# A change to a kernel

A Trainium2 kernel in Tile. Each change is traced through the code before it is run; then its result is given, and at the end why.

## The inputs

From the reference program:

~~~python
kernel_name = 'mk_recurrent_d1_jaxref_r4_d0d26a'
~~~

The reference program's inputs, by name, type and shape:

~~~text
L0_attn_x: float32 [16, 512, 256]
L0_attn_v_w: float32 [256, 256]
L0_attn_v_b: float32 [256]
L0_attn_out_w: float32 [256, 256]
L0_attn_out_b: float32 [256]
L0_attn_qmod_w: float32 [256, 16]
L0_attn_qmod_b: float32 [16]
L0_attn_kmod_w: float32 [256, 16]
L0_attn_kmod_b: float32 [16]
L0_attn_gate_w: float32 [256, 256]
L0_attn_gate_b: float32 [256]
L0_attn_mod_w: float32 [256, 128]
L0_attn_mod_b: float32 [128]
L0_attn_mod_basis: float32 [8, 16, 16]
L0_attn_freqs: float32 [16, 16, 8, 2]
L0_attn_amps: float32 [16, 16, 8]
L0_attn_phases: float32 [16, 16, 8]
L0_attn_cq_w: float32 [256, 128]
L0_attn_ck_w: float32 [256, 128]
L0_attn_ffn_w1: float32 [256, 1024]
L0_attn_ffn_b1: float32 [1024]
L0_attn_ffn_w2: float32 [1024, 256]
L0_attn_ffn_b2: float32 [256]
L0_attn_ln1_g: float32 [256]
L0_attn_ln1_b: float32 [256]
L0_attn_ln2_g: float32 [256]
L0_attn_ln2_b: float32 [256]
L0_ffn_w_gate: float32 [704, 256]
L0_ffn_w_up: float32 [704, 256]
L0_ffn_w_down: float32 [256, 704]
~~~

## The kernel

This version passes the check below. Parts that the changes do not touch are left out, as marked.

~~~python
import itertools
import math
from contextlib import ExitStack
import numpy as np
import concourse.bass as bass
import concourse.tile as tile
from concourse import mybir
from concourse.masks import make_identity
from concourse._compat import with_exitstack
F32 = mybir.dt.float32
I32 = mybir.dt.int32
F32R = mybir.dt.float32r
BF16 = mybir.dt.bfloat16
AF = mybir.ActivationFunctionType
ALU = mybir.AluOpType
AX = mybir.AxisListType
PSUM = bass.MemoryType.PSUM
DRAM = bass.MemoryType.DRAM
B, S, D = 16, 512, 256
H, M, W, R = 16, 16, 8, 8
HD = D // H
I_FF = 704
D_FF = 4 * D
ALPHA, MIX, STEP_A = 3.0, 0.15, 6.0
P = 128
NT = S // P
NC = D // P
CR = 8
SLOT = 32
VS = HD + 1
KS = 4 * CR + 4
KM = KS + 2
RV = 640
NEG = -1.0e30
LN_EPS = 1e-5
ROUND = 12582912.0
TURN = 6.283185
LEVEL = 6291456.0
EXPONENT = 0x7F800000
UNDER = 1.0 + 2.0**-22
@with_exitstack
def tile_block(ctx: ExitStack, tc: tile.TileContext, a: dict, pos: bass.AP, win: bass.AP, out: bass.AP):
    nc = tc.nc
    in_order = mybir.DependencyInfo(mybir.DependencyClass.NoSync, mybir.DependencyReason.DATA)
    class InOrder:
        def __init__(self, engine, fixed):
            self.engine, self.fixed, self.last = engine, fixed, None
        def follow(self, i):
            if self.fixed:
                if self.last is not None:
                    tc.add_manual_dep(i.ins, self.last.name, in_order, reason="order of an engine")
                self.last = i.ins
            return i
        def __getattr__(self, name):
            op = getattr(self.engine, name)
            return lambda *args, **kw: self.follow(op(*args, **kw))
    pe, dve, act = InOrder(nc.tensor, True), InOrder(nc.vector, False), InOrder(nc.scalar, False)
    def row_to_partitions(pool, src, n, name, eng=None):
        t = pool.tile([P, n], F32, name=name, tag=name)
        (eng or nc.sync).dma_start(out=t, in_=src.partition_broadcast(P))
        return t
    keep = ctx.enter_context(tc.tile_pool(name="keep", bufs=1))
    dram = ctx.enter_context(tc.tile_pool(name="scratch", bufs=1, space=DRAM))
    of_rows = keep.tile([P, B, 2, NT], F32, name="of_rows", tag="of_rows")
    rstd = [of_rows[:, b, 0, :] for b in range(B)]
    nmr = [of_rows[:, b, 1, :] for b in range(B)]
    ident = keep.tile([P, P], F32, name="ident", tag="ident")
    make_identity(nc, ident)
    mhalf = keep.tile([P, NT], F32, name="mhalf", tag="mhalf")
    nc.gpsimd.memset(mhalf, -0.5)
    rv = dram.tile([B, H, RV], F32, name="rv", tag="rv")
    sb = ctx.enter_context(tc.tile_pool(name="sb", bufs=1))
    ps_s = ctx.enter_context(tc.tile_pool(name="ps_s", bufs=1, space=PSUM))
    ps_c = ctx.enter_context(tc.tile_pool(name="ps_c", bufs=1, space=PSUM))
    ps = ctx.enter_context(tc.tile_pool(name="ps", bufs=5, space=PSUM))
    def load_x(b, t=None, by=nc.sync):
        if t is None:
            t = sb.tile([P, NT, D], F32, name=f"x_{b}", tag="x", bufs=2)
        by.dma_start(out=t, in_=a["x"][b].rearrange("(t p) d -> p t d", p=P))
        return t
    def statistics(mv, src):
        st = sb.tile([P, nc.vector.BN_STATS_DIM], F32, name="st", tag="st", bufs=2)
        dve.bn_stats(st, src)
        dve.bn_aggr(mv, st)
    def inverse_deviation(rs, var):
        nc.gpsimd.tensor_scalar(rs, var, LN_EPS, None, ALU.add)
        nc.gpsimd.tensor_tensor(rs, rs, mhalf[:, : rs.shape[1]], ALU.pow)
    def row_sums(b):
        return sb.tile([P, NT, 2], F32, name=f"mvx_{b}", tag="mvx", bufs=3)
    def statistics_of(b, x):
        mv = row_sums(b)
        for t in range(NT):
            statistics(mv[:, t, :], x[:, t, :])
        inverse_deviation(rstd[b], mv[:, :, 1])
        nc.gpsimd.tensor_scalar(nmr[b], mv[:, :, 0], -1.0, None, ALU.mult)
        nc.gpsimd.tensor_tensor(nmr[b], nmr[b], rstd[b], ALU.mult)
    def statistics_by_passes(b, x, junk):
        mv = row_sums(b)
# ... lines 99 to 108 left out
        nc.gpsimd.tensor_tensor(rstd[b], rstd[b], mhalf, ALU.pow)
        nc.gpsimd.tensor_tensor(nmr[b], mv[:, :, 0], rstd[b], ALU.mult)
        yield
    def layernorm(src, mean, rs, gain, bias):
        dve.scalar_tensor_tensor(src, src, mean, gain, ALU.subtract, ALU.mult)
        dve.scalar_tensor_tensor(src, src, rs, bias, ALU.mult, ALU.add)
    x_first = load_x(0)
    FR = 2 * 32 + H
    pos_sb = sb.tile([FR, S], F32, name="pos_sb", tag="ct0")
    fr = sb.tile([FR, M * W], F32, name="fr", tag="xqT")
    fr2 = sb.tile([H, M * W, 2], F32, name="fr2", tag="sl", bufs=2)
    dve.memset(pos_sb, 0.0)
    dve.memset(fr, 0.0)
    nc.sync.dma_start(out=fr2, in_=a["freqs"].rearrange("h m w c -> h (m w) c"))
    nc.sync.dma_start(out=fr[64:FR, :], in_=a["phases"].rearrange("h m w -> h (m w)"))
    for c in range(3):
        nc.sync.dma_start(out=pos_sb[32 * c : 32 * c + H, :], in_=pos[c].partition_broadcast(H))
    wq = keep.tile([P, NC, P], F32, name="wq", tag="wq")
    wk = keep.tile([P, NC, P], F32, name="wk", tag="wk")
    wm = keep.tile([P, NC, 2 * H], F32, name="wm", tag="wm")
    m_bias = keep.tile([P, 1], F32, name="m_bias", tag="m_bias")
    wv = keep.tile([P, NC, D], F32, name="wv", tag="wv")
    wo = keep.tile([P, NC, D], F32, name="wo", tag="wo")
    for w, name in ((wq, "cq_w"), (wk, "ck_w")):
        nc.scalar.dma_start(out=w, in_=a[name].rearrange("(c p) n -> p c n", p=P))
    for at, name in ((0, "qmod"), (H, "kmod")):
# ... lines 135 to 139 left out
    NF = D_FF // P
    w1 = keep.tile([P, NC, D_FF], F32, name="w1", tag="w1")
    w2 = keep.tile([P, NF, D], F32, name="w2", tag="w2")
    fb1 = keep.tile([P, NF], F32, name="fb1", tag="fb1")
    sums = keep.tile([P, P], F32R, name="sums", tag="sums")
    rows = keep.tile([P, 3, D], F32R, name="rows", tag="rows")
    NI = (I_FF + P - 1) // P
    wide = [keep.tile([P, NI * P], F32, name=f"wide{i}", tag=f"wide{i}") for i in range(2)]
    for t in wide:
        nc.gpsimd.memset(t[:, I_FF:], 0.0)
    wgT = keep.tile([P, NC, I_FF], F32, name="wgT", tag="wgT")
    wuT = keep.tile([P, NC, I_FF], F32, name="wuT", tag="wuT")
    wdT = keep.tile([P, NI, D], F32, name="wdT", tag="wdT")
    v_aug = [keep.tile([P, NT, H, VS], F32, name=f"va{i}", tag=f"va{i}") for i in range(2)]
    def fp4_stages(dst, src, n, width, eng=dve):
        nb = width // 16
        widest = 2 * D if width <= 2 * D else I_FF
        def temporary(name, columns):
            return sb.tile([P, widest // columns], F32, name=f"{name}{widest}", tag=f"{name}{widest}")[
                :n, : width // columns
            ]
        amax, scale, inv = (temporary(x, 16) for x in ("amax", "scale", "inv"))
        def blocks(t):
            return t.rearrange("p (n k) -> p n k", k=16)
        def per_block(t):
            return t.unsqueeze(2).to_broadcast([n, nb, 16])
        dve.tensor_reduce(amax, blocks(src), AX.X, ALU.max, apply_absolute_value=True)
        dve.tensor_scalar(inv, amax, UNDER / 6.0, UNDER * 1e-12, ALU.mult, ALU.max)
        dve.reciprocal(inv, inv)
        nc.gpsimd.tensor_tensor(blocks(dst), blocks(src), per_block(inv), ALU.mult)
        nc.gpsimd.tensor_scalar(scale, amax, 1.0 / 6.0, 1e-12, ALU.mult, ALU.max)
        yield
        m = sb.tile([P, I_FF], F32, name="m", tag="m")[:n, :width]
        dve.tensor_scalar(m.bitcast(I32), dst.bitcast(I32), EXPONENT, None, ALU.bitwise_and)
        dve.tensor_scalar(m, m, 1.0, LEVEL, ALU.max, ALU.mult)
        yield
        eng.tensor_tensor(dst, dst, m, ALU.add)
        yield
        eng.tensor_tensor(dst, dst, m, ALU.subtract)
        nc.gpsimd.tensor_tensor(blocks(dst), blocks(dst), per_block(scale), ALU.mult)
    def fp4(dst, src, n, width):
        for _ in fp4_stages(dst, src, n, width):
            pass
    def bank(name):
        return ps.tile([P, 512], F32, name=name, tag="mm")
    mm = pe.matmul
    def turn(dst, src, one=ident):
        pe.transpose(dst, src, one)
    mask = sb.tile([P, S], F32, name="mask", tag="mask")
    nc.gpsimd.memset(mask, 0.0)
    nc.gpsimd.affine_select(
        out=mask[:, S - P :], in_=mask[:, S - P :], pattern=[[-1, P]], compare_op=ALU.is_ge, fill=NEG,
        base=P - 1, channel_multiplier=-1,
    )
    q_d = [dram.tile([H, KS, S], F32, name=f"q_d{i}", tag=f"q_d{i}") for i in range(2)]
    k_d = [dram.tile([H, KM, S], F32, name=f"k_d{i}", tag=f"k_d{i}") for i in range(2)]
    units = sb.tile([2 * H, S], F32, name="units", tag="ct1")
    dve.memset(units, 1.0)
    own = 4 * CR
    for i in range(2):
        for image, at in ((q_d[i], own + 2), (k_d[i], own), (k_d[i], own + 4)):
            nc.sync.dma_start(out=image[:, at : at + 2, :], in_=units)
    cp = ps_c.tile([P, S], F32, name="cp", tag="cp")
    xns, vas, gates = {}, {}, {}
    later = []
    def caught_up():
        while later:
            later.pop(0)()
    BURSTS = (
        ((0, 0, 0),), ((1, 0, 0),), ((0, 1, 0), (0, 3, 384)), ((1, 1, 0), (1, 3, 384)), ((0, 2, 0), (1, 2, 256))
    )
    def biased(acc, i, lhs, rhs):
        mm(acc, sums, rows[:, i, :], start=True, stop=False)
        for c in range(len(lhs)):
            mm(acc, lhs[c], rhs[c], start=False, stop=(c == len(lhs) - 1))
    def rows_of(tiles, t):
        return tiles[t // 2][:, t % 2, :]
    def project(b, x):
        xns[b] = []
        for pair in range(2):
            xns[b].append(sb.tile([P, 2, D], F32, name=f"xn_{b}_{pair}", tag="xn", bufs=6))
# ... lines 221 to 225 left out
        xnT = sb.tile([P, NC, S], F32, name=f"xnT_{b}", tag="xnT")
# ... lines 227 to 235 left out
        def halves(name, tag):
            return tuple(
                sb.tile([P, S], F32R, name=f"{name}_{half}_{b}", tag=t, bufs=n)
                for half, t, n in (("hi", "hi", 2), ("lo", tag, 2 if tag == "lo" else 1))
            )
        def split(acc, hi, lo, flip, scale, bias, places):
            step = slice(None, None, -1) if flip else slice(None)
            if bias is None:
                act.activation(hi[:, step], acc, AF.Copy, scale=scale)
                op, by = ALU.mult, scale
            else:
                act.activation(hi[:, step], acc, AF.Identity, bias=bias)
                op, by = ALU.add, bias
            def rest():
                dve.scalar_tensor_tensor(lo[:, step], acc, by, hi[:, step].bitcast(F32), op, ALU.subtract)
                for half, to in zip((hi, lo), places):
                    for place in to:
                        nc.sync.dma_start(out=place, in_=half.bitcast(F32))
            later.append(rest)
# ... lines 255 to 258 left out
            def rest():
                dve.scalar_tensor_tensor(
                    lo[:, step], acc[:, :P], m_bias, hi[:, step].bitcast(F32), ALU.add, ALU.subtract
                )
                for t in range(NT):
                    to = (NT - 1 - t if flip else t) * P
                    nc.sync.dma_start(
                        out=image[:, at : at + 2, to : to + P],
                        in_=both[2 * H * t + p0 : 2 * H * t + p0 + H, :, :].bitcast(F32),
                    )
            later.append(rest)
        def projected(w, n):
            acc = bank(f"qk_{b}_{w.name}")
            for c in range(NC):
                mm(acc[:n], w[:, c, :], xnT[:, c, :], start=(c == 0), stop=(c == NC - 1))
            return acc
        qi, ki = q_d[b % 2], k_d[b % 2]
        def content(image, *which):
            return [image[:, CR * i : CR * (i + 1), :] for i in which]
# ... lines 278 to 290 left out
        ml = sb.tile([P, 4, P], F32R, name=f"ml_{b}", tag="lo", bufs=2)
        for i, p0, image, at, flip in ((0, 0, qi, own, True), (2, H, ki, own + 2, False)):
# ... lines 293 to 303 left out
    def operands(b, g):
        qs, ks = [], []
        for pair in range(2):
            qT = sb.tile([P, S], F32R, name=f"qT_{b}_{g}_{pair}", tag="qT", bufs=4)
            kT = sb.tile([P, S], F32R, name=f"kT_{b}_{g}_{pair}", tag="kT", bufs=4)
            for i in range(2):
                h = 4 * g + 2 * pair + i
                nc.sync.dma_start(out=qT[64 * i : 64 * i + KS, :].bitcast(F32), in_=q_d[b % 2][h])
                nc.sync.dma_start(out=kT[64 * i : 64 * i + KM, :].bitcast(F32), in_=k_d[b % 2][h])
            qs.append(qT)
            ks.append(kT)
        mx = sb.tile([P, 4, NT], F32, name=f"mx_{b}_{g}", tag="mx", bufs=2)
        return qs, ks, mx
    def scores(acc, burst, stationary, moving, rows_):
        for pair, block, at in burst:
            n = S - block * P
            for i in range(2):
                p0 = 64 * i
                mm(
                    acc[i][:, at : at + n],
                    stationary[pair][p0 : p0 + rows_, block * P : (block + 1) * P],
                    moving[pair][p0 : p0 + rows_, :n],
                    start=True,
                    stop=True,
                    skip_group_check=True,
                )
    def maxima(b, g, ops, k):
        qs, ks, mx = ops
        acc = [bank(f"ms_{b}_{g}_{k}_{i}") for i in range(2)]
        scores(acc, BURSTS[k], qs, ks, KS)
        for i in range(2):
            for pair, t, at in BURSTS[k]:
                n = S - t * P
                junk = sb.tile([P, S], BF16, name=f"junk_{b}_{g}_{pair}_{i}_{t}", tag="junk")
                dve.tensor_tensor_reduce(
                    junk[:, :n], acc[i][:, at : at + n], mask[:, S - n :], 1.0, -3.0e38, ALU.add, ALU.max,
                    mx[:, 2 * pair + i, t : t + 1],
                )
    def subtracted(b, g, ops):
        qs, ks, mx = ops
        n = 4 * NT
        mp = bank(f"mp_{b}_{g}")
        turn(mp[:n, :P], mx.rearrange("p h t -> p (h t)"))
        hi = sb.tile([n, P], F32R, name=f"mhi_{b}_{g}", tag="mhi")
        lo = sb.tile([n, P], F32R, name=f"mlo_{b}_{g}", tag="mlo")
        act.activation(hi, mp[:n, :P], AF.Copy, scale=-1.0)
        dve.scalar_tensor_tensor(lo, mp[:n, :P], -1.0, hi.bitcast(F32), ALU.mult, ALU.subtract)
        for pair in range(2):
            for i, half in enumerate((hi, lo)):
                nc.sync.dma_start(
                    out=qs[pair][KS + i :: 64, :].bitcast(F32).rearrange("h (t p) -> h t p", p=P),
                    in_=half[2 * pair * NT : 2 * (pair + 1) * NT, :].bitcast(F32),
                )
    def table_of(b, g):
        table = sb.tile([P, 4, S], F32, name=f"table_{b}_{g}", tag="table", bufs=2)
        line = rv[b, 4 * g, :]
        nc.sync.dma_start(out=table, in_=bass.AP(line.tensor, line.offset, [[1, P], [RV, 4], [1, S]]))
        return table
    def weights(b, g, ops, where, k):
        qs, ks, mx = ops
        burst = BURSTS[k]
        pairs = sorted({pair for pair, _, _ in burst})
        width = sum(S - j * P for pair, j, _ in burst if pair == pairs[0])
        first = (0, 0, 2, 2, 4)[k]
        if pairs[0] == 0:
            where[NT + first] = sb.tile(
                [P, 4, width], F32, name=f"pr_{b}_{g}_{first}", tag=f"pr{first // 2}", bufs=2 if first == 0 else 1
            )
        pr = where[NT + first]
        acc = ps_s.tile([P, 2, S], F32, name=f"ws_{b}_{g}_{k}", tag="ws")
        scores([acc[:, i, :] for i in range(2)], burst, ks, qs, KM)
        mine = slice(2 * pairs[0], 2 * pairs[-1] + 2)
        act.activation(
            pr[:, mine, :].rearrange("p (r i) n -> p r i n", i=2),
            acc[:, :, : width * len(pairs)].rearrange("p i (r n) -> p r i n", n=width),
            AF.Exp,
        )
        for pair, j, at in burst:
            if pair == pairs[0]:
                where[j] = pr[:, :, at : at + S - j * P]
    def tabled(where, table, k):
        heads = {pair for pair, _, _ in BURSTS[k]}
        mine = slice(2 * min(heads), 2 * max(heads) + 2)
        for j in sorted({j for _, j, _ in BURSTS[k]}):
            part = where[j][:, mine, :]
            nc.gpsimd.tensor_tensor(part, part, table[:, mine, j * P :], ALU.mult)
    def context(b, g, where):
        for j in range(NT):
            n = S - j * P
            for i in range(4):
                mm(
                    cp[SLOT * i : SLOT * i + VS, :n],
                    vas[b][:, j, 4 * g + i, :],
                    where[j][:, i, :],
                    start=(j == 0),
                    stop=(j == NT - 1),
                    skip_group_check=True,
                )
    def kept(b, g):
        ct = sb.tile([P, S], F32, name=f"ct_{b}_{g}", tag=f"ct{g}")
        act.copy(ct[:, ::-1], cp)
        cts.append(ct)
    def output(b, h, cts, half, mv):
        cTs = {}
        def normal(t):
            tp = bank(f"ctp_{b}_{t}").rearrange("p (h s) -> p h s", s=SLOT)
            for g in range(H // 4):
                turn(tp[:, 4 * g : 4 * g + 4, :].rearrange("p h s -> p (h s)"), cts[g][:, t * P : (t + 1) * P])
            rinv = sb.tile([P, H], F32, name=f"rinv_{b}_{t}", tag="rinv", bufs=2)
            dve.reciprocal(rinv, tp[:, :, HD])
            cx = sb.tile([P, H, HD], F32, name=f"cx_{b}_{t}", tag="cx", bufs=3)
            dve.tensor_tensor(cx, tp[:, :, 0:HD], rinv.unsqueeze(2).to_broadcast([P, H, HD]), ALU.mult)
            return cx.rearrange("p h d -> p (h d)")
        def turned(t, cx):
            t2 = bank(f"ct2_{b}_{t}")
            for c in range(NC):
                turn(t2[:, c * P : (c + 1) * P], cx[:, c * P : (c + 1) * P])
            cTs[t] = sb.tile([P, D], F32, name=f"cT_{b}_{t}", tag="cx", bufs=3)
            act.copy(cTs[t], t2[:, :D])
        def product(t):
            op = bank(f"op_{b}_{t}")
            cT = cTs[t]
            biased(op[:, :D], 1, [cT[:, c * P : (c + 1) * P] for c in range(NC)], [wo[:, c, :] for c in range(NC)])
            later.append(lambda: add(t, op))
        def add(t, op):
            dve.tensor_tensor(rows_of(h, t), op[:, :D], rows_of(h, t), ALU.add)
            statistics(mv[:, t, :], rows_of(h, t))
        first, second = 2 * half, 2 * half + 1
        cx = normal(first)
        yield 0.43
        cx2 = normal(second)
        yield 0.43
        turned(first, cx)
        yield 0.21
        turned(second, cx2)
        yield 0.21
        product(first)
        yield 0.96
        product(second)
        yield 0.96
    def normalised(b, h, half, mv):
        rs = sb.tile([P, 2], F32, name=f"rs1_{b}_{half}", tag="rs1")
        inverse_deviation(rs, mv[:, 2 * half : 2 * half + 2, 1])
        for i in range(2):
            t = 2 * half + i
            layernorm(rows_of(h, t), mv[:, t, 0:1], rs[:, i : i + 1], g1, b1)
            yield
    def turned_h(b, h, half):
        hT = sb.tile([P, NC, 2 * P], F32, name=f"hT_{b}_{half}", tag="hT")
        tp = bank(f"htp_{b}_{half}")
        for c in range(NC):
            for t in range(2):
                turn(tp[:, (2 * c + t) * P : (2 * c + t + 1) * P], rows_of(h, 2 * half + t)[:, c * P : (c + 1) * P])
        act.copy(hT.rearrange("p c t -> p (c t)"), tp)
        return hT
    def expand(b, half, hT):
        acts = []
        for f in range(NF):
            fp = bank(f"f1_{b}_{half}_{f}")
            for c in range(NC):
                mm(fp[:, : 2 * P], w1[:, c, f * P : (f + 1) * P], hT[:, c, :], start=(c == 0), stop=(c == NC - 1))
            acts.append(sb.tile([P, 2 * P], F32, name=f"act_{b}_{half}_{f}", tag="act", bufs=NF + 2))
            act.activation(acts[f], fp[:, : 2 * P], AF.Gelu, bias=fb1[:, f : f + 1])
        return acts
    def contract(b, h, half, acts, mv):
        def add(t, f2):
            dve.tensor_tensor(rows_of(h, t), f2[:, :D], rows_of(h, t), ALU.add)
            statistics(mv[:, t, :], rows_of(h, t))
        for t in range(2 * half, 2 * half + 2):
            f2 = bank(f"f2_{b}_{t}")
            at = (t % 2) * P
            mm(f2[:, :D], sums, rows[:, 2, :], start=True, stop=False)
            for f in range(NF):
                mm(f2[:, :D], acts[f][:, at : at + P], w2[:, f, :], start=False, stop=(f == NF - 1))
                if f == NF - 1:
                    later.append(lambda t=t, f2=f2: add(t, f2))
                if f % 2:
                    yield 0.88
    def finish(b, h, half, mv, gated):
        rs = sb.tile([P, 2], F32, name=f"rs2_{b}_{half}", tag="rs2")
        inverse_deviation(rs, mv[:, 2 * half : 2 * half + 2, 1])
        for i in range(2):
            t = 2 * half + i
            layernorm(rows_of(h, t), mv[:, t, 0:1], rs[:, i : i + 1], g2, b2)
            xr = sb.tile([P, D], F32, name=f"xr_{b}_{t}", tag="xr", bufs=1)
            nc.sync.dma_start(out=xr, in_=a["x"][b, t * P : (t + 1) * P, :])
            gt = gated[:, t, :]
            nc.gpsimd.tensor_tensor(gt, gt, rows_of(h, t), ALU.mult)
            nc.gpsimd.tensor_tensor(gt, gt, xr, ALU.add)
            nc.sync.dma_start(out=out[b, t * P : (t + 1) * P, :], in_=gt)
            yield
    HI = I_FF // 2
    def quantised(b, t):
        xq = sb.tile([P, 2, D], F32, name=f"xq_{b}_{t}", tag="xq", bufs=2)
        src = xns[b][t // 2].rearrange("p t d -> p (t d)")
        return xq, fp4_stages(xq.rearrange("p t d -> p (t d)"), src, P, 2 * D)
    def turned_x(b, t, xq):
        xq = xq[:, t % 2, :]
        tp = bank(f"xqtp_{b}_{t}")
        for c in range(NC):
            turn(tp[:, c * P : (c + 1) * P], xq[:, c * P : (c + 1) * P])
        xqTs[b, t] = sb.tile([P, D], F32, name=f"xqT_{b}_{t}", tag="xqT")
        act.copy(xqTs[b, t], tp[:, :D])
        yield 0.21
    def hidden(b, t, xqT):
        hid = wide[t % 2]
        def halves():
            for s in range(2):
                cut = slice(s * HI, (s + 1) * HI)
                if s == 1:
                    both = ps_s.tile([P, 2, S], F32, name=f"gu_{b}_{t}", tag="ws")
                    gp, up = both[:, 0, :], both[:, 1, :]
                else:
                    gp, up = bank(f"gp_{b}_{t}"), bank(f"up_{b}_{t}")
                for wT, acc in ((wgT, gp), (wuT, up)):
                    for c in range(NC):
                        mm(
                            acc[:, :HI],
                            xqT[:, c * P : (c + 1) * P],
                            wT[:, c, cut],
                            start=(c == 0),
                            stop=(c == NC - 1),
                        )
                sl = sb.tile([P, HI], F32, name=f"sl_{b}_{t}_{s}", tag="sl", bufs=2)
                act.activation(sl, gp[:, :HI], AF.Silu)
                dve.tensor_tensor(hid[:, cut], up[:, :HI], sl, ALU.mult)
                yield
        return hid, halves(), fp4_stages(hid[:, :I_FF], hid[:, :I_FF], P, I_FF, nc.gpsimd)
    def turned_hidden(b, t, hq):
        hqT = sb.tile([P, NI, P], F32, name=f"hqT_{b}_{t}", tag="hqT")
        for first, count in ((0, 4), (4, 2)):
            tp = bank(f"hqtp_{b}_{t}_{first}")
            for i in range(count):
                turn(tp[:, i * P : (i + 1) * P], hq[:, (first + i) * P : (first + i + 1) * P])
            act.copy(hqT[:, first : first + count, :].rearrange("p i t -> p (i t)"), tp[:, : count * P])
            hqTs[b, t] = hqT
            yield 0.43 if first == 0 else 0.21
    def gate(b, t, hqT):
        dp = bank(f"dp_{b}_{t}")
        for i in range(NI):
            mm(dp[:, :D], hqT[:, i, :], wdT[:, i, :], start=(i == 0), stop=(i == NI - 1))
        act.activation(gates[b][:, t, :], dp[:, :D], AF.Silu)
    def expect(function):
        act.activation(ready, mhalf[:, 0:1], function)
    FIRST_PLAN = (
        ("ccpd|ccpur|cdxr|cdr|cdr", "rrpp"),
        ("dddr|dcr|dcpr|dcrx|cyydd", "rrpp"),
        ("rp|px|rp|r|yy", "pp"),
        ("|px|t|yyt|tt", ""),
    )
    PLAN = ("cll|xcc|lly|ly|l", "llk|llxy|ly|lc|h", "ff|ff|fx|ffy|fyh", "ff|ff|fx|ffy|fy")
    def keeping(b, g):
        kept(b, g)
        yield 0.0
    def turning_h(b, half):
        turned_hs[half] = turned_h(b, xns[b], half)
        yield 0.43
    def take(pieces, count):
        yield from itertools.islice(pieces, count)
    amps_rows = sb.tile([H, M * W], F32, name="amps_rows", tag="mhi")
    nc.scalar.dma_start(out=amps_rows, in_=a["amps"].rearrange("h m w -> h (m w)"))
    def early(n, name):
        return sb.tile([P, D], F32, name=name, tag="act", bufs=NF + 2)[:n]
# ... lines 567 to 569 left out
    mb = sb.tile([P, 1], F32, name="mb", tag="mb")
    basis = sb.tile([P, M], F32, name="basis", tag="basis")
    window = sb.tile([P, S], F32, name="window", tag="hT")
    zeros = sb.tile([P, 2, RV - S], F32, name="zeros", tag="mlo")
# ... lines 574 to 576 left out
    plain = sb.tile([1, 3, D], F32, name="plain", tag="pr1")
    low = sb.tile([1, 3, D], F32R, name="low", tag="hqT")
    for i, name in enumerate(("v_b", "out_b", "ffn_b2")):
        nc.scalar.dma_start(out=plain[:, i, :], in_=a[name].rearrange("(o n) -> o n", o=1))
    dve.memset(rows.bitcast(F32), 0.0)
    dve.memset(sums.bitcast(F32), 1.0)
    statistics_of(0, x_first)
    act.copy(rows[0:1], plain)
    dve.tensor_tensor(low, plain, rows[0:1].bitcast(F32), ALU.subtract)
    nc.sync.dma_start(out=rows[1:2].bitcast(F32), in_=low.bitcast(F32))
    for t in v_aug:
        nc.gpsimd.memset(t, 1.0)
    pooled_first = sb.tile([P, NC], F32, name="pooled_first", tag="pooled_first")
    x_second = load_x(1)
    def raw_weights(name, parts):
        t = wide[int(name[-1]) % 2]
        for to, cut, src in parts:
            nc.sync.dma_start(out=t[to, cut], in_=src)
        return t
    every = slice(0, P)
    def gate_and_up_weights():
        last, half = 5 * P, I_FF - 5 * P
        both = ((a["w_gate"], wgT), (a["w_up"], wuT))
        def loaded(i):
            if i < 4:
                (src, wT), first = both[i % 2], i // 2 * 2
                parts = [(every, slice(k * D, (k + 1) * D), src[(first + k) * P : (first + k + 1) * P, :]) for k in range(2)]
                places = [(wT[:, :, first * P : (first + 2) * P], 0, 2 * P)]
            elif i == 4:
                parts = [(every, slice(k * D, (k + 1) * D), both[k][0][last - P : last, :]) for k in range(2)]
                places = [(both[k][1][:, :, last - P : last], k * P, P) for k in range(2)]
            else:
                parts = [(slice(k * half, (k + 1) * half), slice(0, D), both[k][0][last:, :]) for k in range(2)]
                places = [(both[k][1][:, :, last:], k * half, half) for k in range(2)]
            return i, raw_weights(f"raw_{i}", parts), D if i == 5 else 2 * D, places
        turning, coming = None, loaded(0)
# ... lines 613 to 623 left out
        yield 0.2
    def turn_weights(i, raw, width, places):
        tp = bank(f"wtp_{i}")
        rows_ = width // NC
        for k in range(width // D):
            for c in range(NC):
                turn(tp[:, c * rows_ + k * P : c * rows_ + (k + 1) * P], raw[:, k * D + c * P : k * D + (c + 1) * P])
        for to, at, n in places:
            act.copy(to, tp[:, :width].rearrange("p (c n) -> p c n", c=NC)[:, :, at : at + n])
# ... lines 633 to 635 left out
    for _ in take(beginning, 7):
        caught_up()
    ops = operands(0, 0)
    def banded(name, free, pattern, base, width):
        t = sb.tile([P] + free, F32, name=name, tag=name)
        nc.gpsimd.memset(t, 1.0)
        nc.gpsimd.affine_select(
            out=t, in_=t, pattern=pattern, compare_op=ALU.is_ge, fill=0.0, base=base, channel_multiplier=1
        )
        nc.gpsimd.affine_select(
            out=t, in_=t, pattern=[[-k, n] for k, n in pattern], compare_op=ALU.is_ge, fill=0.0,
            base=width - 1 - base, channel_multiplier=-1,
        )
        return t
# ... lines 650 to 661 left out
    own_rows = sb.tile([FR, H], F32, name="own_rows", tag="mdT")
    dve.memset(own_rows, 0.0)
    for c in range(3):
        at = slice(32 * c, 32 * c + H)
# ... lines 666 to 669 left out
    frs = sb.tile([FR, H, M * W], F32, name="frs", tag="pr0", bufs=2)
# ... lines 671 to 675 left out
    amp = sb.tile([P, H, 2 * M], F32, name="amp", tag="ct2")
# ... lines 677 to 686 left out
    def gate_tables(first, n, pT):
# ... lines 688 to 691 left out
        mdT = sb.tile([P, B], F32, name=f"mdT_{first}", tag="mdT")
# ... lines 693 to 700 left out
        mx = sb.tile([B, H], F32, name=f"gmx_{first}", tag="gmx")[:n]
# ... lines 702 to 704 left out
        sm = sb.tile([B, H], F32, name=f"gsm_{first}", tag="gsm")[:n]
# ... lines 706 to 714 left out
        dens = sb.tile([P, 2, S], F32, name=f"dens_{first}", tag="table", bufs=2)
# ... lines 716 to 736 left out
    pT_first = sb.tile([P, NC, 1], F32, name="pT_first", tag="pT_first")
    dve.tensor_scalar(pT_first[:, :, 0], pooled_first, 1.0 / S, None, ALU.mult)
    kernels = sb.tile([P, 2, S], F32, name="kernels", tag="gated", bufs=2)
    tables = gate_tables(0, 1, pT_first)
    next(gate_and_up)
    rests = {}
    for k in range(H // 2 + 1):
        if k < H // 2:
            rests[k] = sb.tile([P, 2, S], F32, name=f"rest{k}", tag="table", bufs=2)
            if k % 2:
                arg = ps_s.tile([P, 2, S], F32, name=f"arg{k}", tag="ws")
                places = [(arg, rests[k])]
                arg = [arg[:, e, :] for e in range(2)]
            else:
                arg = [bank(f"arg{k}_{e}") for e in range(2)]
                places = [(arg[e], rests[k][:, e, :]) for e in range(2)]
            for e in range(2):
                mm(arg[e], frs[:, 2 * k + e, :], pos_sb, start=True, stop=True)
            for src, rest in places:
                dve.tensor_scalar(rest, src, ROUND, None, ALU.add)
                dve.scalar_tensor_tensor(rest, rest, -ROUND, src, ALU.add, ALU.subtract)
        if k in (1, 3, 5):
            next(tables)
        if k in (2, 4, 6, 8):
            next(gate_and_up)
        if k > 0:
            k -= 1
            tag, bufs = (("pr1", 1), ("gated", 2))[k % 2]
            sines = sb.tile([P, 2, S], F32, name=f"sines{k}", tag=tag, bufs=bufs)
            act.activation(sines, rests[k], AF.Sin, scale=-TURN)
# ... lines 767 to 775 left out
    for _ in tables:
        pass
    for k in range(len(BURSTS)):
        maxima(0, 0, ops, k)
        next(beginning, None)
    subtracted(0, 0, ops)
    xq, stages = quantised(0, 0)
    for _ in stages:
        pass
    def down_weights(c):
        raw = wide[1]
        if c == 0:
            raw = sb.tile([P, NI * P], F32, name="raw_d", tag="hqT")
            nc.gpsimd.memset(raw[:, I_FF:], 0.0)
        nc.sync.dma_start(out=raw[:, :I_FF], in_=a["w_down"][c * P : (c + 1) * P, :])
        stages = fp4_stages(raw[:, :I_FF], raw[:, :I_FF], P, I_FF)
        for _ in range(3):
            next(stages)
            yield
        for _ in stages:
            pass
        yield
        for first, count in ((0, 4), (4, 2)):
# ... lines 799 to 808 left out
    b1 = row_to_partitions(keep, a["ln1_b"], D, "b1")
    g2 = row_to_partitions(keep, a["ln2_g"], D, "g2")
    b2 = row_to_partitions(keep, a["ln2_b"], D, "b2")
    nc.sync.dma_start(out=wo, in_=a["out_w"].rearrange("(c p) n -> p c n", p=P))
    pooled = early(B - 1, "pooled")
    seconds, pooled_rows = {}, [early(1, f"pooled_row{i}") for i in range(2)]
    def pool_of(b):
        acc = bank(f"pooled_{b}")
        for t in range(NT):
            mm(acc[:1, :D], rstd[b][:, t : t + 1], seconds[b][:, t, :], start=(t == 0), stop=(t == NT - 1))
        row = pooled_rows[b % 2]
        act.copy(row, acc[:1, :D])
        nc.sync.dma_start(out=pooled[b - 1 : b, :], in_=row)
    def load_ahead(b):
        place = None
        if b % 6 > 1:
            i = b % 6 - 2
            place = (w1, w2)[i // 2].rearrange("p c n -> p (c n)")[:, (i % 2) * NT * D : (i % 2 + 1) * NT * D]
            place = place.rearrange("p (t d) -> p t d", t=NT)
        seconds[b] = load_x(b, place, nc.sync if b < 7 else nc.scalar)
    def means():
        for b in range(1, B):
            pool_of(b)
            if b + 6 < B:
                load_ahead(b + 6)
            yield
    def gates_of_rest():
        shift = bank("shift")
        for t in range(NT):
            mm(shift[: B - 1, :1], of_rows[:, 1:, 1, t], sums[:, :1].bitcast(F32), start=(t == 0), stop=(t == NT - 1))
        dve.tensor_scalar(pooled, pooled, shift[: B - 1, :1], None, ALU.add)
        tp = bank("pooled_tp")
        for c in range(NC):
            turn(tp[:, c * B : c * B + B - 1], pooled[:, c * P : (c + 1) * P], ident[: B - 1, : B - 1])
        pT = sb.tile([P, NC, B - 1], F32, name="pT", tag="pT")
        act.activation(
            pT, tp[:, : NC * B].rearrange("p (c b) -> p c b", b=B)[:, :, : B - 1], AF.Copy, scale=1.0 / S
        )
        yield from gate_tables(1, B - 1, pT)
    seconds[1] = x_second
    for b in range(2, 7):
# ... lines 850 to 853 left out
    }
    def reading(letters):
        for letter in letters:
            b = reads.pop(0)
            if letter == "r":
                statistics_of(b, seconds[b])
                yield
            else:
                yield from statistics_by_passes(b, seconds[b], junk_row)
    reads = list(range(1, B))
    for _ in reading("RRRRRR"):
        pass
    for _ in range(2):
        next(first_hand["p"])
    first_hand["r"] = reading("RrrRrrrrr")
    STEPS = 4 * B
    waiting, hq, cts, turned_hs, acts, coming, mv = None, None, [], {}, {}, None, None
    xqTs, hqTs = {}, {}
    xqs = {0: xq}
    stages = iter(())
    ready = sb.tile([P, 1], F32, name="ready", tag="ready")
    ahead = operands(0, 1)
    dve.fixed = act.fixed = True
    for s in range(STEPS + NT):
        b, g = divmod(s, H // 4)
        old = b - 1
        attends, has_old = s < STEPS, b > 0
        following = divmod(s + 1, H // 4) if s + 1 < STEPS else None
        if waiting is not None:
            context(*waiting)
            if g != 1 or b == 0 or not attends:
                kept(*waiting[:2])
            waiting = None
        def pieces():
            nonlocal mv
            if g == 0:
                mv = sb.tile([P, NT, 2], F32, name=f"mv1_{old}", tag="mv1")
                for half in range(2):
                    yield from output(old, xns[old], cts[:4], half, mv)
            elif g == 1:
                turned_hs[0] = turned_h(old, xns[old], 0)
                yield
            else:
                if g == 2:
                    mv = sb.tile([P, NT, 2], F32, name=f"mv2_{old}", tag="mv2")
                yield from contract(old, xns[old], g - 2, acts[g - 2], mv)
                if g == 2:
                    turned_hs[1] = turned_h(old, xns[old], 1)
                    yield
            if hq is not None:
                yield from turned_hidden(*before, hq)
        if attends and g == 0:
            gates[b] = sb.tile([P, NT, D], F32, name=f"gated_{b}", tag="gated", bufs=2)
        plan = None
        if attends and has_old:
            if g == 0:
                mv = sb.tile([P, NT, 2], F32, name=f"mv1_{old}", tag="mv1")
            if g == 2:
                mv = sb.tile([P, NT, 2], F32, name=f"mv2_{old}", tag="mv2")
            hand = {
                "c": coming,
                "l": output(old, xns[old], cts[:4], g, mv) if g < 2 else None,
                "k": keeping(b, 0) if g == 1 else None,
                "f": contract(old, xns[old], g - 2, acts[g - 2], mv) if g > 1 else None,
                "x": turned_x(b, g, xqs[s // 2]),
                "y": turned_hidden(*before, hq),
                "h": turning_h(old, g - 1) if g in (1, 2) else None,
            }
            plan = PLAN[g].split("|")
        elif attends:
            if g == 0:
                coming = project(1, x_second)
            hand = {
                **first_hand, "c": coming, "x": turned_x(b, g, xqs[s // 2]),
                "y": turned_hidden(*before, hq) if g > 0 else None,
            }
            plan = FIRST_PLAN[g][0].split("|")
        if attends:
            where = {}
            early_table = s != -1
            if early_table:
                table = table_of(b, g)
            for k in range(len(BURSTS)):
                weights(b, g, ops, where, k)
                if early_table:
                    tabled(where, table, k)
                if following:
                    maxima(*following, ahead, k)
                caught_up()
                for letter in plan[k]:
                    next(hand[letter] or iter(()), None)
            if not early_table:
                table = table_of(b, g)
                for k in range(len(BURSTS)):
                    tabled(where, table, k)
            waiting = (b, g, where)
        for _ in () if plan else pieces():
            caught_up()
        caught_up()
        if has_old and (g == 1 or not attends):
            cts = cts[4:]
        norms = iter(())
        if has_old:
            if g < 2:
                norms = (
                    _ for half in ((g,) if attends else (0, 1) if g == 0 else ()) for _ in normalised(old, xns[old], half, mv)
                )
            else:
                norms = finish(old, xns[old], g - 2, mv, gates[old])
        gating = before if hq is not None else None
        hq = None
        pair, more = {1: (b, 2), 2: (b + 1, 0)}.get(g), iter(())
        if pair and pair[0] < B:
            xqs[(4 * pair[0] + pair[1]) // 2], more = quantised(*pair)
            next(more)
        if attends:
            hq, halves, stages = hidden(b, g, xqTs.pop((b, g)))
            before = (b, g)
            ops = ahead
            next(halves)
            if following:
                subtracted(*following, ahead)
            next(norms, None)
            next(norms, None)
            next(halves)
            next(stages)
            for _ in more:
                pass
            if has_old and g == 0 and b + 1 < B:
                for _ in take(coming, 2):
                    caught_up()
                caught_up()
            if has_old and g == 3 and b + 1 < B:
                for _ in coming:
                    pass
            if g == 3 and b + 2 < B:
                coming = project(b + 2, load_x(b + 2))
                next(coming)
        if gating:
            gate(*gating, hqTs.pop(gating))
        if has_old and g in (1, 2):
            acts[g - 1] = expand(old, g - 1, turned_hs[g - 1])
        if not attends:
            for _ in norms:
                pass
        if attends and not has_old:
            for _ in stages:
                pass
            for letter in FIRST_PLAN[g][1]:
                next(hand[letter], None)
                caught_up()
        if s == NT - 1:
            for w, name in ((w1, "ffn_w1"), (w2, "ffn_w2")):
                nc.sync.dma_start(out=w, in_=a[name].rearrange("(c p) n -> p c n", p=P))
        expect(AF.Exp)
        if s + 2 < STEPS:
            ahead = operands(*divmod(s + 2, H // 4))
        for _ in stages:
            pass
        for _ in norms:
            pass
_ATTN = [
    "x", "v_w", "v_b", "out_w", "out_b", "qmod_w", "qmod_b", "kmod_w", "kmod_b", "gate_w", "gate_b",
    "mod_w", "mod_b", "mod_basis", "freqs", "amps", "phases", "cq_w", "ck_w", "ffn_w1", "ffn_b1",
    "ffn_w2", "ffn_b2", "ln1_g", "ln1_b", "ln2_g", "ln2_b",
]
_INS = {f"L0_attn_{n}": n for n in _ATTN} | {f"L0_ffn_{n}": n for n in ("w_gate", "w_up", "w_down")}
def _shape_constants():
    d = np.arange(S - 1, -1, -1).astype(np.float32)
    p1 = d / np.float32(S)
    p2 = np.sign(d) * np.sqrt(d + np.float32(1e-6)) / np.float32(math.sqrt(S))
    pos = np.stack([p1, p2, np.ones_like(d)]).astype(np.float32)
    win = np.exp(-(d**2) / np.float32(2.0 * (S / 4.0) ** 2)).astype(np.float32)
    return pos, win
def kernel(**inputs):
    import concourse.bacc as _bacc
    from concourse.bass_utils import run_bass_kernel_spmd as _run
    nc = _bacc.Bacc("TRN2", target_bir_lowering=False, num_devices=1)
    arrays, args = {}, {}
    def add(name, value):
        value = np.ascontiguousarray(value)
        arrays[f"in_{name}_dram"] = value
        return nc.dram_tensor(
            f"in_{name}_dram", value.shape, mybir.dt.from_np(value.dtype), kind="ExternalInput"
        ).ap()
    for name, short in _INS.items():
        args[short] = add(name, inputs[name])
    pos, win = (add(n, v) for n, v in zip(("pos", "win"), _shape_constants()))
    out = nc.dram_tensor("out_0_dram", (B, S, D), F32, kind="ExternalOutput").ap()
    with tile.TileContext(nc) as tc:
        tile_block(tc, args, pos, win, out)
    r = _run(nc, [arrays], core_ids=[0])
    return r.results[0]["out_0_dram"]
~~~

## The check

Each version is built for the chip and then run in the instruction-level simulator with its race detector on. The run must end, and the outputs must be finite and agree with the reference within bounds. A version can fail by a data race, a semaphore race, a deadlock, NaN or inf, wrong values, a read of memory that it has not written, or a refusal by the build. The simulator fills memory that was never written with NaN and refuses most reads of bytes that still belong to an earlier tile. Tile gives a tile its slot at its first write; tiles of one tag take their slots in the order in which the code first writes them, while other ready work may be reordered; a deadlock over slots is found when the kernel is built.

## Change 1, to the kernel above

~~~diff
--- before.py
+++ after.py
@@ -151,7 +151,7 @@
     wuT = keep.tile([P, NC, I_FF], F32, name="wuT", tag="wuT")
     wdT = keep.tile([P, NI, D], F32, name="wdT", tag="wdT")
     v_aug = [keep.tile([P, NT, H, VS], F32, name=f"va{i}", tag=f"va{i}") for i in range(2)]
-    def fp4_stages(dst, src, n, width, eng=dve):
+    def fp4_stages(dst, src, n, width, engines=(dve, dve)):
         nb = width // 16
         widest = 2 * D if width <= 2 * D else I_FF
         def temporary(name, columns):
@@ -173,9 +173,9 @@
         dve.tensor_scalar(m.bitcast(I32), dst.bitcast(I32), EXPONENT, None, ALU.bitwise_and)
         dve.tensor_scalar(m, m, 1.0, LEVEL, ALU.max, ALU.mult)
         yield
-        eng.tensor_tensor(dst, dst, m, ALU.add)
+        engines[0].tensor_tensor(dst, dst, m, ALU.add)
         yield
-        eng.tensor_tensor(dst, dst, m, ALU.subtract)
+        engines[1].tensor_tensor(dst, dst, m, ALU.subtract)
         nc.gpsimd.tensor_tensor(blocks(dst), blocks(dst), per_block(scale), ALU.mult)
     def fp4(dst, src, n, width):
         for _ in fp4_stages(dst, src, n, width):
@@ -331,6 +331,7 @@
         qs, ks, mx = ops
         acc = [bank(f"ms_{b}_{g}_{k}_{i}") for i in range(2)]
         scores(acc, BURSTS[k], qs, ks, KS)
+        yield
         for i in range(2):
             for pair, t, at in BURSTS[k]:
                 n = S - t * P
@@ -493,6 +494,7 @@
             nc.sync.dma_start(out=out[b, t * P : (t + 1) * P, :], in_=gt)
             yield
     HI = I_FF // 2
+    ROUNDING = [[dve if e == "d" else nc.gpsimd for e in by] for by in ("dg", "gg", "dd", "dg")]
     def quantised(b, t):
         xq = sb.tile([P, 2, D], F32, name=f"xq_{b}_{t}", tag="xq", bufs=2)
         src = xns[b][t // 2].rearrange("p t d -> p (t d)")
@@ -528,7 +530,7 @@
                 act.activation(sl, gp[:, :HI], AF.Silu)
                 dve.tensor_tensor(hid[:, cut], up[:, :HI], sl, ALU.mult)
                 yield
-        return hid, halves(), fp4_stages(hid[:, :I_FF], hid[:, :I_FF], P, I_FF, nc.gpsimd)
+        return hid, halves(), fp4_stages(hid[:, :I_FF], hid[:, :I_FF], P, I_FF, ROUNDING[t])
     def turned_hidden(b, t, hq):
         hqT = sb.tile([P, NI, P], F32, name=f"hqT_{b}_{t}", tag="hqT")
         for first, count in ((0, 4), (4, 2)):
@@ -551,7 +553,7 @@
         ("rp|px|rp|r|yy", "pp"),
         ("|px|t|yyt|tt", ""),
     )
-    PLAN = ("cll|xcc|lly|ly|l", "llk|llxy|ly|lc|h", "ff|ff|fx|ffy|fyh", "ff|ff|fx|ffy|fy")
+    PLAN = ("cll!|xcc|lly|ly|l", "ll!k|llx|lyh|lcy|c", "ff|ff|fx|ffy|fyh", "ff|ff|fx|ffy|fy")
     def keeping(b, g):
         kept(b, g)
         yield 0.0
@@ -776,7 +778,8 @@
     for _ in tables:
         pass
     for k in range(len(BURSTS)):
-        maxima(0, 0, ops, k)
+        for _ in maxima(0, 0, ops, k):
+            pass
         next(beginning, None)
     subtracted(0, 0, ops)
     xq, stages = quantised(0, 0)
@@ -874,42 +877,19 @@
     ready = sb.tile([P, 1], F32, name="ready", tag="ready")
     ahead = operands(0, 1)
     dve.fixed = act.fixed = True
-    for s in range(STEPS + NT):
+    for s in range(STEPS):
         b, g = divmod(s, H // 4)
-        old = b - 1
-        attends, has_old = s < STEPS, b > 0
+        old, has_old = b - 1, b > 0
         following = divmod(s + 1, H // 4) if s + 1 < STEPS else None
         if waiting is not None:
             context(*waiting)
-            if g != 1 or b == 0 or not attends:
+            if g != 1 or not has_old:
                 kept(*waiting[:2])
-            waiting = None
-        def pieces():
-            nonlocal mv
-            if g == 0:
-                mv = sb.tile([P, NT, 2], F32, name=f"mv1_{old}", tag="mv1")
-                for half in range(2):
-                    yield from output(old, xns[old], cts[:4], half, mv)
-            elif g == 1:
-                turned_hs[0] = turned_h(old, xns[old], 0)
-                yield
-            else:
-                if g == 2:
-                    mv = sb.tile([P, NT, 2], F32, name=f"mv2_{old}", tag="mv2")
-                yield from contract(old, xns[old], g - 2, acts[g - 2], mv)
-                if g == 2:
-                    turned_hs[1] = turned_h(old, xns[old], 1)
-                    yield
-            if hq is not None:
-                yield from turned_hidden(*before, hq)
-        if attends and g == 0:
+        if g == 0:
             gates[b] = sb.tile([P, NT, D], F32, name=f"gated_{b}", tag="gated", bufs=2)
-        plan = None
-        if attends and has_old:
-            if g == 0:
-                mv = sb.tile([P, NT, 2], F32, name=f"mv1_{old}", tag="mv1")
-            if g == 2:
-                mv = sb.tile([P, NT, 2], F32, name=f"mv2_{old}", tag="mv2")
+        if has_old:
+            if g % 2 == 0:
+                mv = sb.tile([P, NT, 2], F32, name=f"mv{1 + g // 2}_{old}", tag=f"mv{1 + g // 2}")
             hand = {
                 "c": coming,
                 "l": output(old, xns[old], cts[:4], g, mv) if g < 2 else None,
@@ -920,7 +900,7 @@
                 "h": turning_h(old, g - 1) if g in (1, 2) else None,
             }
             plan = PLAN[g].split("|")
-        elif attends:
+        else:
             if g == 0:
                 coming = project(1, x_second)
             hand = {
@@ -928,75 +908,60 @@
                 "y": turned_hidden(*before, hq) if g > 0 else None,
             }
             plan = FIRST_PLAN[g][0].split("|")
-        if attends:
-            where = {}
-            early_table = s != -1
-            if early_table:
-                table = table_of(b, g)
-            for k in range(len(BURSTS)):
-                weights(b, g, ops, where, k)
-                if early_table:
-                    tabled(where, table, k)
-                if following:
-                    maxima(*following, ahead, k)
-                caught_up()
-                for letter in plan[k]:
+        where = {}
+        table = table_of(b, g)
+        for k in range(len(BURSTS)):
+            weights(b, g, ops, where, k)
+            tabled(where, table, k)
+            found = maxima(*following, ahead, k) if following else iter(())
+            next(found, None)
+            letters = plan[k] if "!" in plan[k] else "!" + plan[k]
+            for letter in letters:
+                if letter == "!":
+                    for _ in found:
+                        pass
+                    caught_up()
+                else:
                     next(hand[letter] or iter(()), None)
-            if not early_table:
-                table = table_of(b, g)
-                for k in range(len(BURSTS)):
-                    tabled(where, table, k)
-            waiting = (b, g, where)
-        for _ in () if plan else pieces():
-            caught_up()
+        waiting = (b, g, where)
         caught_up()
-        if has_old and (g == 1 or not attends):
+        if has_old and g == 1:
             cts = cts[4:]
         norms = iter(())
         if has_old:
-            if g < 2:
-                norms = (
-                    _ for half in ((g,) if attends else (0, 1) if g == 0 else ()) for _ in normalised(old, xns[old], half, mv)
-                )
-            else:
-                norms = finish(old, xns[old], g - 2, mv, gates[old])
+            norms = normalised(old, xns[old], g, mv) if g < 2 else finish(old, xns[old], g - 2, mv, gates[old])
         gating = before if hq is not None else None
-        hq = None
         pair, more = {1: (b, 2), 2: (b + 1, 0)}.get(g), iter(())
         if pair and pair[0] < B:
             xqs[(4 * pair[0] + pair[1]) // 2], more = quantised(*pair)
             next(more)
-        if attends:
-            hq, halves, stages = hidden(b, g, xqTs.pop((b, g)))
-            before = (b, g)
-            ops = ahead
-            next(halves)
-            if following:
-                subtracted(*following, ahead)
-            next(norms, None)
-            next(norms, None)
-            next(halves)
-            next(stages)
-            for _ in more:
+        hq, halves, stages = hidden(b, g, xqTs.pop((b, g)))
+        before = (b, g)
+        ops = ahead
+        next(halves)
+        if following:
+            subtracted(*following, ahead)
+        next(norms, None)
+        next(norms, None)
+        next(halves)
+        next(stages)
+        for _ in more:
+            pass
+        if has_old and g == 0 and b + 1 < B:
+            for _ in take(coming, 2):
+                caught_up()
+            caught_up()
+        if has_old and g == 3 and b + 1 < B:
+            for _ in coming:
                 pass
-            if has_old and g == 0 and b + 1 < B:
-                for _ in take(coming, 2):
-                    caught_up()
-                caught_up()
-            if has_old and g == 3 and b + 1 < B:
-                for _ in coming:
-                    pass
-            if g == 3 and b + 2 < B:
-                coming = project(b + 2, load_x(b + 2))
-                next(coming)
+        if g == 3 and b + 2 < B:
+            coming = project(b + 2, load_x(b + 2))
+            next(coming)
         if gating:
             gate(*gating, hqTs.pop(gating))
         if has_old and g in (1, 2):
             acts[g - 1] = expand(old, g - 1, turned_hs[g - 1])
-        if not attends:
-            for _ in norms:
-                pass
-        if attends and not has_old:
+        if not has_old:
             for _ in stages:
                 pass
             for letter in FIRST_PLAN[g][1]:
@@ -1010,8 +975,39 @@
             ahead = operands(*divmod(s + 2, H // 4))
         for _ in stages:
             pass
-        for _ in norms:
+    old = B - 1
+    h, gated = xns[old], gates[old]
+    x_last = load_x(old)
+    context(*waiting)
+    kept(*waiting[:2])
+    mv = sb.tile([P, NT, 2], F32, name="mv1_last", tag="mv1")
+    hand = [output(old, h, cts, half, mv) for half in range(2)] + [turned_hidden(*before, hq)]
+    for i in (0, 0, 2, 2, 1, 1, 0, 0, 1, 1):
+        next(hand[i])
+    gate(*before, hqTs.pop(before))
+    expect(AF.Gelu)
+    for half in range(2):
+        for _ in hand[half]:
             pass
+        caught_up()
+        for _ in normalised(old, h, half, mv):
+            pass
+    for half in range(2):
+        acts[half] = expand(old, half, turned_h(old, h, half))
+    mv = sb.tile([P, NT, 2], F32, name="mv2_last", tag="mv2")
+    for half in range(2):
+        for i, _ in enumerate(contract(old, h, half, acts[half], mv)):
+            if i % 4 < 3:
+                continue
+            caught_up()
+            t = 2 * half + i // 4
+            rs = sb.tile([P, 2], F32, name=f"rs_last_{t}", tag="rs2")
+            inverse_deviation(rs[:, :1], mv[:, t : t + 1, 1])
+            layernorm(rows_of(h, t), mv[:, t, 0:1], rs[:, :1], g2, b2)
+            gt = gated[:, t, :]
+            dve.tensor_tensor(gt, gt, rows_of(h, t), ALU.mult)
+            dve.tensor_tensor(gt, gt, x_last[:, t, :], ALU.add)
+            nc.sync.dma_start(out=out[old, t * P : (t + 1) * P, :], in_=gt)
 _ATTN = [
     "x", "v_w", "v_b", "out_w", "out_b", "qmod_w", "qmod_b", "kmod_w", "kmod_b", "gate_w", "gate_b",
     "mod_w", "mod_b", "mod_basis", "freqs", "amps", "phases", "cq_w", "ck_w", "ffn_w1", "ffn_b1",
~~~

### Trace

1. Hunks in order.
 - `fp4_stages`: `eng` becomes `engines`, one for the add and one for the subtract on `dst` and `m`.
 - `maxima`: a `yield` after `scores`, so two "mm" banks are open before the DVE reads them.
 - `ROUNDING`: per-`t` engine pairs, passed by `hidden`.
 - `PLAN`: "!" marks when the maxima are read; in row 1, `h` and `y` move and a second `c` is added.
 - The pre-loop `maxima` call is drained.
 - Main loop: 64 trips, `pieces` and the `attends` branches removed, `mv` tags formatted, table always early, norms taken by two `next` calls.
 - Tail: new straight code for batch 15. It touches, among others, tags "x", "mv1", "mv2", "cx", "act", "hT", "rs1", "rs2" and the "mm" banks.

2. `engines`: are the new operands legal? `dst` and `m` are SBUF F32 tiles, `gp` and `up` are not operands here, so the GpSimd subtract touches no PSUM. `for by in ("dg", "gg", "dd", "dg")` gives four pairs and `t` = `g` runs 0 to 3. `m` has tag "m" with one slot; `for _ in more` finishes before the later `for _ in stages`, so the two users of "m" follow one another. Both engines compute in fp32. This closes.

3. `maxima` as a generator: is every result consumed? Before the loop, `for _ in maxima(0, 0, ops, k)`. Inside, `next(found, None)` issues the scores and the "!" letter drains the rest; a segment with no "!" gets one by `"!" + plan[k]`, the empty segment of FIRST_PLAN[3] included. At s = 63 `found` is `iter(())`. Every `mx` column is therefore written before `subtracted`.

4. Banks at "ll!k" (g = 1): two `ms` banks, then `ctp` for two tiles, four of five. `dve.reciprocal` and the `cx` product free each `ctp` ahead of the maxima reads in DVE order. At "cll!" one piece of `project` sits between; its printed parts release through ACT and `later`, but the piece itself is partly left out, so its bank count cannot be closed here. No verdict rests on it.

5. Letter counts. Row 1: `l` 2+2+1+1 = 6, matching the six yields of `output`; `y` twice, matching `turned_hidden`; `h` once, before `expand(old, 0, turned_hs[0])`; `k` after both `normal` calls that read the old `ct0`. One more `c` only brings `project` forward, and g = 3 still drains it. Rows 2 and 3 have eight `f`, matching four yields per tile times two tiles in `contract`.

6. The removed `for _ in norms`: are norms cut short? `normalised` and `finish` each yield after each of two tiles, and two `next(norms, None)` calls run both. `waiting` is overwritten each trip, and the removed `hq = None` is followed by a new `hq`. At (15, 1) `cts = cts[4:]` leaves the ct of (15, 0); (15, 1) and (15, 2) are kept at the next two steps and (15, 3) in the tail, so `cts` has four entries. Closed.

7. Tail, `cx` tag, three slots. The order 0,0,2,2,1,1 writes `cx_0`, `cx_1`, `cx_2`, `cx_3` before any `turned`. Does `cx_3` block for ever? Its DVE write needs `cx_0` freed by the transposes of `turned(0)`. Those come later on the PE, but the PE before them only runs `normal(3)`, whose bank `ctp_3` is one of five. `turned(0)` takes another bank, and `cx_3` follows.
 The `cT` copies go on likewise: `cT_0` takes the slot of `cx_1`, `cT_1` that of `cx_2`, `cT_2` that of `cx_3`. `cT_3` needs `cT_0` freed by `product(0)`. Ahead of that on the PE is only `gate`, into a bank `dp`. Banks held are `ct2_3`, `dp` and `op_0`, so the PE arrives and the wait ends.

8. Products, norms and residual: `caught_up()` after each half runs both adds, so `mv` is written before `inverse_deviation`. `turned_h` for half 1 needs the single `hT` slot, freed by the half 0 matmuls already ahead of it. Nothing sticks there.

9. Next lines: `for half in range(2): acts[half] = expand(old, half, turned_h(old, h, half))`, and only after that loop the `contract` loop. How many `act` tiles are alive? NF = 1024/128 = 8, so 16 are written. The tag has `bufs=NF + 2` = 10 slots, and the diff does not alter that number. In the main loop half 1 is expanded at g = 2 after `contract` of half 0 has been issued; the tail no longer has that order.

10. By hand. Half 0 writes eight `act` tiles, slots 1 to 8. Half 1, f = 0 and f = 1, takes slots 9 and 10. The Gelu of f = 2 needs a slot. The earliest to be freed is `acts[0][0]`, read by `contract(old, h, 0, ...)` at f = 0 for t = 0 and again for t = 1. None of those matmuls has run.

11. Can the PE reach `contract` past the stalled ACT? `expand` fills one `bank(f"f1_...")` per f from "mm", `bufs=5`, and each is freed by its own Gelu. `act.fixed` is True, so the Gelu for f = 3 to 7 stands behind f = 2. Banks f = 2, 3, 4, 5, 6 fill all five. The matmul for f = 7 needs a sixth and waits for the Gelu of f = 2. `pe` is `InOrder(nc.tensor, True)`, so the `contract` matmuls stand behind f = 7; the "mm" first-write order also puts `f2` after `f1_..._7`.

12. Is there a way out? A `contract` bank would also have to come from the same five. Gelu f = 2 waits for `contract`, `contract` for matmul f = 7, f = 7 for a bank, and the bank for Gelu f = 2. The Trainium skill gives matmuls in program order on TensorE and a strict FIFO on ScalarE, so the engines offer no overtaking either. The cycle is closed.

13. The remaining tail: `x_last` has shape [P, NT, D] and is loaded before its reads; `i % 4 < 3` skips to the fourth yield of each tile, where `caught_up()` supplies `mv[:, t]`; the residual operands are SBUF F32. No fault there.

14. Weighing: the slot cycle of steps 9 to 12 does not depend on timing, since six stalled banks are needed and five exist. The unresolved bank count of step 4 is at most possible. The forecast is that the build finds the slot deadlock between "act" and "mm" in the tail.

Verdict before the run: it deadlocks (chance of passing: 4 in 100).

### Result

The version deadlocked.

~~~text
DeadlockException: Deadlock detected!
Tile act_15_1_2_19657 (needed by I-19658, InstActivation from kernel.py::56) is waiting for a slot of tag 'act' of pool 'sb' (bufs=10); all of that tag's slots are held by act_15_0_0_19600, act_15_0_1_19605, act_15_0_2_19610, act_15_0_3_19615, act_15_0_4_19620, act_15_0_5_19625, act_15_0_6_19630, act_15_0_7_19635, act_15_1_0_19647, act_15_1_1_19652.
Tile f1_15_1_7_19679 (needed by I-19680, InstMatmult from kernel.py::56) is waiting for a slot of tag 'mm' of pool 'ps' (bufs=5); all of that tag's slots are held by f1_15_1_2_19654, f1_15_1_3_19659, f1_15_1_4_19664, f1_15_1_5_19669, f1_15_1_6_19674.
If the tiles on a line above must be live at the same time, raise bufs= for their tag or give some of them another tag.
  line 1039, in kernel: with tile.TileContext(nc) as tc:
~~~

## Trying a fix

Steps 9 to 12 found it: `act_15_1_2` wants an eleventh "act" slot while `act_15_0_0` to `act_15_0_7` await `contract`, and `f1_15_1_7` wants a sixth "mm" bank behind `f1_15_1_2` to `f1_15_1_6`. `contract` of half 0 must precede `expand` of half 1.

~~~diff
--- before.py
+++ after.py
@@ -993,8 +993,7 @@
         for _ in normalised(old, h, half, mv):
             pass
+    mv = sb.tile([P, NT, 2], F32, name="mv2_last", tag="mv2")
     for half in range(2):
         acts[half] = expand(old, half, turned_h(old, h, half))
-    mv = sb.tile([P, NT, 2], F32, name="mv2_last", tag="mv2")
-    for half in range(2):
         for i, _ in enumerate(contract(old, h, half, acts[half], mv)):
             if i % 4 < 3:
~~~

Each half now expands and contracts before the next. Half 1 takes two free "act" slots, and its other six are freed by half 0 matmuls already ahead on the PE, so the Gelus return their banks. `turned_h` of half 1 reads tiles 2 and 3, which `contract` of half 0 leaves alone. The remaining risk is a later fault that the deadlock hid, such as the bank count of step 4 or the DVE order in the tail; neither shows a cycle in the printed lines. Chance of passing: 88 in 100.

The patched version passed the check.

The run confirms that no slot deadlock or later fault remains for the check; the patched version was not run on a chip. The patch cures the fault and gives up issuing both `expand` calls back to back. "must precede" is too strong: the first two Gelus of half 1 had free slots.

## Why change 1 failed

The deciding rule is that a tile takes its slot at its first write, and that tiles of one tag are first written in the order of the code. It comes from the check's text. A writer that waits for a slot therefore needs the slot's last reader to be reachable without it.

Before the change the main loop gave that order: `acts[1]` is expanded at g = 2, after `contract` of half 0, which the letters issue for the earlier batches and `pieces` for batch 15.

On a chip. The build stops while the instructions are being ordered, so no program exists and nothing reaches a chip.

The trace in hindsight. Steps 9 to 12 decided it, and the message bears out both of their waits.

Step 8 holds for what it looks at: "Nothing sticks there" speaks only of the `hT` slot, for which the message names no wait.

Step 4 rested on left-out lines of `project`. The patched version keeps the same PLAN rows, so its pass settles that doubt for the build and the simulator. It also keeps the lines behind steps 2, 3, 5, 6, 7 and 13, and the check found no fault in them.

To carry over. When a pipelined last step is rewritten as straight code, count, against `bufs`, the tiles of each tag that are written before the last reader of the earliest of them is issued, and check whether the stalled writers hold the PSUM banks that the matmuls ahead of that reader need.
